# A change to a kernel

A Trainium2 kernel in raw Bass. Each change is traced through the code before it is run; then its result is given, and at the end why.

## The inputs

The reference program's inputs, by name, type and shape:

~~~text
x: float32 [16, 512, 512]
ctx_1024: float32 [16, 120, 512]
cond_1024: float32 [16, 512]
L0_xcond_Wq: float32 [512, 512]
L0_xcond_bq: float32 [512]
L0_xcond_Wkv: float32 [512, 1024]
L0_xcond_bkv: float32 [1024]
L0_xcond_Wp: float32 [512, 512]
L0_xcond_bp: float32 [512]
L0_xcond_Wss_q: float32 [512, 1024]
L0_xcond_bss_q: float32 [1024]
L0_xcond_Wss_kv: float32 [512, 1024]
L0_xcond_bss_kv: float32 [1024]
~~~

## The kernel

This version passes the check below.

~~~python
import concourse.bass as bass
from concourse import mybir
from contextlib import ExitStack
def adaln_cross_attention_kernel(
    nc: bass.Bass,
    x: bass.AP,
    ctx_kv: bass.AP,
    cond: bass.AP,
    Wq: bass.AP,
    bq: bass.AP,
    Wkv: bass.AP,
    bkv: bass.AP,
    Wp: bass.AP,
    bp: bass.AP,
    Wss_q: bass.AP,
    bss_q: bass.AP,
    Wss_kv: bass.AP,
    bss_kv: bass.AP,
    out: bass.AP,
):
    f32, f32r = mybir.dt.float32, mybir.dt.float32r
    ALU, ACT, AX = mybir.AluOpType, mybir.ActivationFunctionType, mybir.AxisListType
    P = 128
    NB, L, D = x.shape
    KV = ctx_kv.shape[1]
    NH = 16
    DH = D // NH
    NC = D // P
    NT = L // P
    HG = P // DH
    EPS = 1e-5
    SCALE = float(DH) ** -0.5
    UNITS = NB * NC
    PAIR = 2 * NC
    GB = 4
    NG = NB // GB
    GN = GB * KV
    KS = 3 * DH + 1
    CT = 32
    TN = 2 * D * CT // P
    Q_AHEAD, XT_AHEAD, OUT_BEHIND = 2, 7, 6
    HI, LO = 0, 1
    PASSES = ((HI, HI), (HI, LO), (LO, HI))
    X_AHEAD = XT_AHEAD + 2
    assert NC == NT == HG == 4 and 3 * DH == 96
    x_tiles = x.rearrange("b (t p) n -> (b t) p n", p=P)
    out_tiles = out.rearrange("b (t p) n -> (b t) p n", p=P)
    k_scratch = nc.dram_tensor("k_scratch", [NC, HG, 3 * DH, 1 + NB, KV], f32, kind="Internal").ap()[:, :, :, 1:, :]
    v_scratch = nc.dram_tensor("v_scratch", [NB, KV, D], f32, kind="Internal").ap()
    ctx = ExitStack()
    with ctx:
        def sb(name, shape, dt=f32, where=ctx):
            return where.enter_context(nc.sbuf_tensor(name, shape, dt))
        def sem(name):
            return ctx.enter_context(nc.semaphore(name))
        with ExitStack() as early:
            wss = [sb("wss_kv", [P, NC, 2 * D], f32, early), sb("wss_q", [P, NC, 2 * D], f32, early)]
        xT = sb("xT", [P, 2, 2, NC, L], f32r)
        wq = sb("wq", [P, 2, NC, D], f32r)
        wp = sb("wp", [P, 2, NC, D], f32r)
        outT = sb("outT", [P, 2, 2 * NC, L], f32r)
        stack = sb("stack", [P, 2, 2, HG, L], f32r)
        qT = sb("qT", [P, 2, 2, 2, L], f32r)
        xin = sb("xin", [P, NT, D])
        xres = sb("xres", [P, 4, D])
        h = sb("h", [P, NT, D])
        probs = sb("probs", [P, HG, L])
        onorm = sb("onorm", [P, 2, L])
        rsum = sb("rsum", [P, L])
        xaff = sb("xaff", [P, 2, L])
        kst = sb("kst", [P, 2, HG, KV], f32r)
        kh = sb("kh", [P, 2, KV], f32r)
        kbd = sb("kbd", [P, 2, HG, KV], f32r)
        vt = sb("vt", [P, 2, D])
        bp_bc = sb("bp_bc", [P, D])
        ident = sb("ident", [P, P])
        ones = sb("ones", [P, DH])
        headmask = sb("headmask", [P, HG])
        minus_half = sb("minus_half", [P, 4])
        eps4 = sb("eps4", [P, 4])
        vecrows = sb("vecrows", [24, P])
        vecs = sb("vecs", [P, 24])
        csT = sb("csT", [P, NC, CT])
        aff = [sb("aff_kv", [P, 2 * NC, NB]), sb("aff_q", [P, 2 * NC, NB])]
        one_zero = sb("one_zero", [P, 2 * NC])
        affb = sb("affb", [P, 2, 2 * NC])
        bst = sb("bst", [P, 4, 6])
        mv = sb("mv", [P, 2, 4, 2])
        rstd = sb("rstd", [P, 2, 4])
        mneg = sb("mneg", [P, HG, NT], f32r)
        mT = sb("mT", [HG * NT, 2, P], f32r)
        def wk(hl, k):
            return outT[:, hl, k, :]
        def wv(hl, k):
            return outT[:, hl, NC + k, :]
        def ctxT(g, hl, k):
            return stack[:, g % 2, hl, k, 0:GN]
        def ctx_aff(g, k):
            return (onorm if g == 0 and k >= 2 else xaff)[:, k % 2, 0:GN]
        def kout(c, hl):
            return qT[:, c // 2, c % 2, hl, 0:GN]
        hctx, cin = probs[0:KV], xres[0:KV]
        staging = (xin, h)
        crow, cexp = vt[0:NB, 0, :], vt[0:NB, 1, :]
        csilu, bv_bc = xaff[0:NB, 0, :], rsum
        def f(ap):
            return ap.bitcast(f32)
        table_rows = vt[:, 1, 0:TN]
        S = ctx.enter_context(nc.psum_tensor("S", [P, 4, 512], f32))
        pA = ctx.enter_context(nc.psum_tensor("pA", [P, 512], f32))
        pB = ctx.enter_context(nc.psum_tensor("pB", [P, 512], f32))
        pV = ctx.enter_context(nc.psum_tensor("pV", [P, 512], f32))
        pD = ctx.enter_context(nc.psum_tensor("pD", [P, 512], f32))
        def kv_bank(g, n):
            return (pA, pB, pV, pD)[n % 4] if g < NG - 1 else (pV, pD)[n % 2]
        def kv_wait(eng, g, n):
            back = 4 if g < NG - 1 else 2
            if g * (NC + GB) + n + 1 > back:
                eng.wait_ge(s_kvout, g * (NC + GB) + n + 1 - back)
        table_bank = (pB[:, 0:TN], S[:, 0, 0:TN])
        tableT_bank = (pV[:, 0:TN], S[:, 3, 0:TN])
        s_wss = [sem("s_wss_kv_in"), sem("s_wss_q_in")]
        s_cond, s_vecrows, s_bv, s_bp = sem("s_cond_in"), sem("s_vecrows_in"), sem("s_bv_in"), sem("s_bp_in")
        s_win = [sem(f"s_weight_in{n}") for n in range(4)]
        s_ctx = sem("s_ctx_in")
        s_const, s_ident, s_mask = sem("s_const"), sem("s_ident"), sem("s_mask")
        s_cexp, s_cden, s_crec, s_silu = sem("s_cexp"), sem("s_cden"), sem("s_crec"), sem("s_silu")
        s_early, s_earlyc = sem("s_early_transposed"), sem("s_early_copied")
        s_ss, s_ssc, s_sst, s_ssb = sem("s_ss"), sem("s_ss_copied"), sem("s_ss_transposed"), sem("s_ss_biased")
        s_whi, s_wlo = sem("s_weight_hi"), sem("s_weight_lo")
        s_cst, s_cag, s_cve, s_crs = sem("s_ctx_stats"), sem("s_ctx_aggr"), sem("s_ctx_vareps"), sem("s_ctx_rstd")
        s_hctx = sem("s_ctx_normalised")
        s_ct, s_ctm, s_ctb, s_cthi, s_ctlo = (sem("s_ctxT"), sem("s_ctxT_scaled"), sem("s_ctxT_biased"),
                                              sem("s_ctxT_hi"), sem("s_ctxT_lo"))
        s_kv, s_kvout, s_khi = sem("s_kv_product"), sem("s_kv_evacuated"), sem("s_k_hi")
        s_kst_out = [sem(f"s_k_stored{c}") for c in range(NC)]
        s_v_out = [sem("s_v_stored0"), sem("s_v_stored1")]
        s_x = sem("s_x_in")
        s_xres = [sem(f"s_xres_in{n}") for n in range(4)]
        s_store = [sem(f"s_y_stored{n}") for n in range(4)]
        s_kst = [sem("s_kst_in0"), sem("s_kst_in1")]
        s_kh = [sem("s_kh_in0"), sem("s_kh_in1")]
        s_v = [sem("s_v_in0"), sem("s_v_in1")]
        s_qst = [sem("s_qstack_in0"), sem("s_qstack_in1")]
        s_mst = [sem("s_mstack_in0"), sem("s_mstack_in1")]
        (u_qproj, u_qhi, u_qlo, u_kbd, u_smax, u_mneg, u_mt, u_mtc, u_st, u_exp, u_av, u_lnsum, u_rsum, u_rerr, u_scaled,
         u_onorm, u_ohi, u_olo, u_out, u_resb, u_y, u_xt, u_xaff, u_xlo) = (sem("u_" + n) for n in (
            "qproj qhi qlo kbd smax mneg mt mtcopied st exp av lnsum rsum rerr scaled onorm outhi outlo out "
            "resbiased y xt xaff xlo").split())
        b_stats, b_aggr, b_vareps, b_rstd, b_h, b_aff = (sem("b_" + n) for n in
                                                         "stats aggr vareps rstd h aff".split())
        block = ctx.enter_context(nc.Block())
        XT0 = -XT_AHEAD
        class Step:
            def __init__(self, i, k):
                self.i, self.k = i, k
                self.static = isinstance(i, int)
            def has(self, d):
                return not self.static or 0 <= PAIR * self.i + self.k + d < UNITS
            def unit(self, d):
                return self.i * PAIR + (self.k + d)
            def batch(self, d):
                return self.i * 2 + (self.k + d) // NC
            def chunk(self, d):
                return (self.k + d) % NC
            def wait(self, eng, s, d, per=1, base=0):
                if not self.static:
                    eng.wait_ge(s, self.i * (PAIR * per) + ((self.k + d + 1) * per + base))
                    return
                n = min(PAIR * self.i + self.k + d + 1, UNITS)
                if n > 0:
                    eng.wait_ge(s, n * per + base)
            def wait_batch(self, eng, s, d, back=0):
                if not self.static:
                    eng.wait_ge(s, self.i * 2 + ((self.k + d) // NC + 1 - back))
                    return
                n = (PAIR * self.i + self.k + d) // NC + 1 - back
                if n > 0:
                    eng.wait_ge(s, n)
            def wait_units_of_batch(self, eng, s, d, back=0):
                if not self.static:
                    eng.wait_ge(s, self.i * PAIR + ((self.k + d) // NC + 1 - back) * NC)
                    return
                n = ((PAIR * self.i + self.k + d) // NC + 1 - back) * NC
                if n > 0:
                    eng.wait_ge(s, n)
            def wait_ring(self, eng, sems, d, dmas=1):
                m = len(sems)
                s = sems[(self.k + d) % m]
                if not self.static:
                    eng.wait_ge(s, self.i * (PAIR // m * 16 * dmas) + ((self.k + d) // m + 1) * 16 * dmas)
                    return
                n = (PAIR * self.i + self.k + d) // m + 1
                if n > 0:
                    eng.wait_ge(s, n * 16 * dmas)
            def wait_pair(self, eng, sems, d, dmas):
                m = (self.k + d) // 2
                n = PAIR // 4 * self.i + m // 2 + 1
                if not self.static or n > 0:
                    eng.wait_ge(sems[m % 2], n * (16 * dmas))
            def wait_batch_dma(self, eng, sems, d):
                bk = (self.k + d) // NC
                if not self.static:
                    eng.wait_ge(sems[bk % 2], self.i * 16 + (bk // 2 + 1) * 16)
                    return
                eng.wait_ge(sems[bk % 2], ((2 * self.i + bk) // 2 + 1) * 16)
        def out_bank(t):
            return pA if t.static and not t.has(0) and t.k % 2 else pB
        def steps(eng, step, first=-X_AHEAD):
            for k in range(first, PAIR - 1):
                step(Step(0, k))
            with eng.Fori(1, NB // 2 - 1) as i:
                for k in range(-1, PAIR - 1):
                    step(Step(i, k))
            for k in range(-1, PAIR + OUT_BEHIND):
                step(Step(NB // 2 - 1, k))
        @block.sync
        def _(sp):
            sp.dma_start(crow, cond).then_inc(s_cond, 16)
            sp.dma_start(cin, ctx_kv[0:GB].rearrange("b t n -> t b n")).then_inc(s_ctx, 16)
            sp.dma_start(wss[0][:, :, :], Wss_kv.rearrange("(k p) n -> p k n", p=P)).then_inc(s_wss[0], 16)
            for row, src in ((0, bss_kv), (8, bss_q), (16, bq), (20, bkv[0:D])):
                n = src.shape[0] // P
                sp.dma_start(vecrows[row:row + n, :], src.rearrange("(a n) -> a n", n=P)).then_inc(s_vecrows, 16)
            weights = [Wkv[:, 0:D], Wkv[:, D:2 * D], Wq, Wp]
            for n in range(2):
                sp.dma_start(staging[n][:, :, :], weights[n].rearrange("(k p) n -> p k n", p=P)).then_inc(s_win[n], 16)
            sp.dma_start(bv_bc[:, :], bkv[D:2 * D].rearrange("(a n) -> a n", a=1).broadcast_to([P, D])).then_inc(s_bv, 16)
            sp.wait_ge(s_hctx, 1)
            sp.dma_start(cin, ctx_kv[GB:2 * GB].rearrange("b t n -> t b n")).then_inc(s_ctx, 16)
            for n in range(2, 4):
                sp.wait_ge(s_whi, n - 1)
                sp.wait_ge(s_wlo, n - 1)
                sp.dma_start(staging[n - 2][:, :, :], weights[n].rearrange("(k p) n -> p k n", p=P)).then_inc(s_win[n], 16)
            def step(t):
                d = X_AHEAD
                if t.chunk(d) == 0 and t.has(d):
                    if t.static and PAIR * t.i + t.k + d == 0:
                        sp.wait_ge(s_whi, 4)
                        sp.wait_ge(s_wlo, 4)
                    t.wait_batch(sp, b_h, d, back=1)
                    sp.dma_start(xin[:, :, :], x[bass.ds(t.batch(d), 1)].rearrange("a (t p) n -> p (a t) n", p=P))\
                      .then_inc(s_x, 16)
                if t.static and PAIR * t.i + t.k == 2:
                    for c in range(NC):
                        sp.wait_ge(s_kst_out[c], 16 * 3 * NG)
                    for par in range(2):
                        sp.wait_ge(s_v_out[par], 16 * NG * GB // 2)
                if t.has(2):
                    t.wait(sp, u_kbd, 0)
                    sp.dma_start(f(kh[:, t.k % 2, :]), k_scratch[t.chunk(2), :, 0:DH, bass.ds(t.batch(2), 1), :])\
                      .then_inc(s_kh[t.k % 2], 16)
                if t.has(1):
                    par = (t.k + 1) % 2
                    t.wait(sp, u_st, -1)
                    sp.dma_start(f(kst[0:3 * DH, par]),
                                 k_scratch[t.chunk(1), :, :, bass.ds(t.batch(1), 1), :]
                                 .rearrange("j r b n -> r j (b n)")).then_inc(s_kst[par], 16)
                q = Q_AHEAD
                if t.has(q) and (t.k + q) % 2:
                    par = ((t.k + q) // 2) % 2
                    t.wait(sp, u_qlo, q)
                    for s, hl in enumerate((HI, HI, LO)):
                        for j in range(HG):
                            sp.dma_start(f(stack[DH * s:DH * (s + 1), par, :, j, :]),
                                         f(qT[DH * j:DH * (j + 1), par, :, hl, :])).then_inc(s_qst[par], 16)
                if t.chunk(1) == 0 and t.has(1):
                    t.wait_units_of_batch(sp, u_av, 1, back=2)
                    par = ((t.k + 1) // NC) % 2
                    sp.dma_start(vt[0:KV, par, :], v_scratch[bass.ds(t.batch(1), 1)].rearrange("a t n -> (a t) n"))\
                      .then_inc(s_v[par], 16)
                if t.has(-OUT_BEHIND):
                    t.wait(sp, u_y, -OUT_BEHIND)
                    slot = (t.k - OUT_BEHIND) % 4
                    sp.dma_start(out_tiles[bass.ds(t.unit(-OUT_BEHIND), 1)].rearrange("a p n -> (a p) n"),
                                 xres[:, slot, :]).then_inc(s_store[slot], 16)
                if t.has(-3):
                    if not (t.static and PAIR * t.i + t.k - 3 < 4):
                        t.wait_ring(sp, s_store, -7)
                    slot = (t.k - 3) % 4
                    sp.dma_start(xres[:, slot, :],
                                 x_tiles[bass.ds(t.unit(-3), 1)].rearrange("a p n -> (a p) n")).then_inc(s_xres[slot], 16)
            for g in range(NG):
                if g == NG - 2:
                    step(Step(0, -X_AHEAD))
                    step(Step(0, XT0 - 1))
                if g == NG - 1:
                    for k in range(XT0, XT0 + 3):
                        step(Step(0, k))
                for c in range(NC):
                    sp.wait_ge(s_kvout, g * (NC + GB) + (c + 1))
                    for s, hl in enumerate((HI, LO, HI)):
                        sp.dma_start(k_scratch[c, :, DH * s:DH * (s + 1), g * GB:(g + 1) * GB, :], f(kout(c, hl)))\
                          .then_inc(s_kst_out[c], 16)
                if g == NG - 1:
                    for k in range(XT0 + 3, -1):
                        step(Step(0, k))
                if g + 2 < NG:
                    sp.wait_ge(s_hctx, g + 2)
                    sp.dma_start(cin, ctx_kv[(g + 2) * GB:(g + 3) * GB].rearrange("b t n -> t b n")).then_inc(s_ctx, 16)
                for b in range(GB):
                    sp.wait_ge(s_kvout, g * (NC + GB) + (NC + b + 1))
                    sp.dma_start(v_scratch[g * GB + b], onorm[0:KV, b % 2, :]).then_inc(s_v_out[b % 2], 16)
                    if g == NG - 1 and b == GB - 2:
                        step(Step(0, -1))
                if g == 0:
                    sp.dma_start(wss[1][:, :, :], Wss_q.rearrange("(k p) n -> p k n", p=P)).then_inc(s_wss[1], 16)
                    sp.dma_start(bp_bc[:, :], bp.rearrange("(a n) -> a n", a=1).broadcast_to([P, D])).then_inc(s_bp, 16)
            steps(sp, step, 0)
            for s in s_store:
                sp.wait_ge(s, 16 * UNITS // 4)
        @block.gpsimd
        def _(pool):
            gp = nc.gpsimd
            gp.memset(ident[:, :], 0.0).then_inc(s_ident, 1)
            pool.wait_ge(s_ident, 1)
            gp.affine_select(out=ident[:, :], in_=ident[:, :], compare_op=ALU.not_equal, fill=1.0, base=0,
                             pattern=[[-1, P]], channel_multiplier=1).then_inc(s_ident, 1)
            pool.wait_ge(s_ident, 2)
            gp.memset(headmask[:, :], 1.0).then_inc(s_mask, 1)
            pool.wait_ge(s_mask, 1)
            gp.affine_select(out=headmask[:, :], in_=headmask[:, :], compare_op=ALU.is_ge, fill=0.0, base=0,
                             pattern=[[-DH, HG]], channel_multiplier=1).then_inc(s_mask, 1)
            pool.wait_ge(s_mask, 2)
            gp.affine_select(out=headmask[:, :], in_=headmask[:, :], compare_op=ALU.is_ge, fill=0.0, base=DH - 1,
                             pattern=[[DH, HG]], channel_multiplier=-1).then_inc(s_mask, 1)
            pool.wait_ge(s_mask, 3)
            pool.wait_ge(s_const, 1)
            def rstd_of_x(t):
                if t.has(XT_AHEAD + 1) and t.chunk(XT_AHEAD + 1) == 0:
                    par = ((t.k + XT_AHEAD + 1) // NC) % 2
                    t.wait_batch(pool, b_aggr, XT_AHEAD + 1)
                    gp.tensor_tensor(rstd[:, par, :], mv[:, par, :, 1], eps4[:, :], ALU.add).then_inc(b_vareps, 1)
                    t.wait_batch(pool, b_vareps, XT_AHEAD + 1)
                    gp.tensor_tensor(rstd[:, par, :], rstd[:, par, :], minus_half[:, :], ALU.pow).then_inc(b_rstd, 1)
            def step(t):
                if not t.has(0):
                    rstd_of_x(t)
                if t.has(1):
                    par = (t.k + 1) % 2
                    t.wait_ring(pool, s_kh, 1)
                    t.wait(pool, u_smax, -1)
                    gp.tensor_tensor(kbd[:, par],
                                     f(kh[:, par, :]).rearrange("p (a n) -> p a n", a=1).broadcast_to([P, HG, KV]),
                                     headmask[:, :].rearrange("p (j a) -> p j a", a=1).broadcast_to([P, HG, KV]),
                                     ALU.mult).then_inc(u_kbd, 1)
                w = XT_AHEAD - 1
                if t.has(w):
                    par, k = ((t.k + w) // NC) % 2, t.chunk(w)
                    t.wait(pool, u_xaff, w)
                    gp.tensor_tensor(xT[:, LO, par, k, :], xaff[:, (t.k + w) % 2, :], f(xT[:, HI, par, k, :]),
                                     ALU.subtract).then_inc(u_xlo, 1)
                if t.has(-2):
                    t.wait(pool, u_ohi, -2)
                    gp.tensor_tensor(outT[:, LO, (t.k - 2) % (2 * NC), :], onorm[:, t.k % 2, :],
                                     f(outT[:, HI, (t.k - 2) % (2 * NC), :]), ALU.subtract).then_inc(u_olo, 1)
                if t.has(0):
                    rstd_of_x(t)
                if t.has(-5):
                    slot = (t.k - 5) % 4
                    t.wait_ring(pool, s_xres, -5)
                    gp.tensor_tensor(xres[:, slot, :], xres[:, slot, :], bp_bc[:, :], ALU.add).then_inc(u_resb, 1)
            for g in range(NG):
                pool.wait_ge(s_cag, g + 1)
                gp.tensor_tensor(rstd[0:KV, 0, :], mv[0:KV, 0, :, 1], eps4[0:KV, :], ALU.add).then_inc(s_cve, 1)
                pool.wait_ge(s_cve, g + 1)
                gp.tensor_tensor(rstd[0:KV, 0, :], rstd[0:KV, 0, :], minus_half[0:KV, :], ALU.pow).then_inc(s_crs, 1)
                if g == NG - 1:
                    step(Step(0, XT0 - 1))
                for k in range(NC):
                    pool.wait_ge(s_cthi, g * NC + (k + 1))
                    gp.tensor_tensor(ctxT(g, LO, k), ctx_aff(g, k), f(ctxT(g, HI, k)), ALU.subtract)\
                      .then_inc(s_ctlo, 1)
            pool.wait_ge(s_bp, 16)
            steps(pool, step, XT0)
        @block.scalar
        def _(act):
            sc = nc.scalar
            sc.preload_act_table_set("natural_log_exp_and_others")
            act.wait_ge(s_cond, 16)
            sc.activation(cexp, crow, ACT.Exp, scale=-1.0).then_inc(s_cexp, 1)
            weights = [outT[:, HI, 0:NC], outT[:, HI, NC:2 * NC], wq[:, HI], wp[:, HI]]
            def weight_hi(n):
                act.wait_ge(s_win[n], 16)
                sc.activation(weights[n], staging[n % 2][:, :, :], ACT.Copy).then_inc(s_whi, 1)
            def ctx_hi(g):
                for k in range(NC):
                    act.wait_ge(s_ctb, g * NC + (k + 1))
                    if k == 0 and g >= 2:
                        act.wait_ge(s_kv, (g - 1) * (NC + GB))
                    sc.activation(ctxT(g, HI, k), ctx_aff(g, k), ACT.Copy).then_inc(s_cthi, 1)
            def step(t):
                q = Q_AHEAD
                if t.static and PAIR * t.i + t.k + q == 0:
                    for c in range(NC):
                        act.wait_ge(s_kst_out[c], 16 * 3 * NG)
                if t.has(q):
                    t.wait(act, u_qproj, q)
                    t.wait(act, u_smax, q - 4)
                    t.wait_pair(act, s_qst, q - 4, 3 * HG)
                    sc.activation(qT[:, ((t.k + q) // 2) % 2, t.k % 2, HI, :], pA[:, :], ACT.Identity,
                                  bias=vecs[:, 16 + t.chunk(q):17 + t.chunk(q)]).then_inc(u_qhi, 1)
                if t.has(-1):
                    t.wait(act, u_st, -1)
                    t.wait(act, u_av, -2)
                    sc.activation(probs[0:KV, :, :], S[0:KV, :, :], ACT.Exp, scale=SCALE).then_inc(u_exp, 1)
                if t.has(0):
                    t.wait(act, u_mtc, 0)
                    t.wait(act, u_st, -2)
                    act.dma_start(f(stack[3 * DH:KS, (t.k // 2) % 2, t.k % 2]), f(mT[:, t.k % 2, :]))\
                       .then_inc(s_mst[t.k % 2], 16)
                if t.has(-2):
                    t.wait(act, u_onorm, -2)
                    t.wait(act, u_out, -7)
                    sc.activation(outT[:, HI, (t.k - 2) % (2 * NC), :], onorm[:, t.k % 2, :], ACT.Copy)\
                      .then_inc(u_ohi, 1)
                if t.has(-1):
                    t.wait(act, u_av, -1)
                    t.wait(act, u_onorm, -2)
                    sc.activation(rsum[:, :], pD[:, :], ACT.Ln).then_inc(u_lnsum, 1)
                    t.wait(act, u_lnsum, -1)
                    sc.activation(rsum[:, :], rsum[:, :], ACT.Exp, scale=-1.0).then_inc(u_rsum, 1)
                w = XT_AHEAD
                if t.has(w):
                    par, k = ((t.k + w) // NC) % 2, t.chunk(w)
                    t.wait(act, u_xt, w)
                    t.wait_batch(act, b_aff, w)
                    t.wait_units_of_batch(act, u_qproj, w, back=2)
                    t.wait(act, u_xlo, w - 2)
                    for dst in (xT[:, HI, par, k, :], xaff[:, (t.k + w) % 2, :]):
                        last = sc.activation(dst, pB[:, :], ACT.Identity, bias=affb[:, par, NC + k:NC + k + 1],
                                             scale=affb[:, par, k:k + 1])
                    last.then_inc(u_xaff, 1)
            weight_hi(0)
            ctx_hi(0)
            weight_hi(1)
            for g in range(NG):
                for c in range(NC):
                    act.wait_ge(s_kv, g * (NC + GB) + (c + 1))
                    if g > 0:
                        act.wait_ge(s_kst_out[c], g * 48)
                    sc.activation(kout(c, HI), kv_bank(g, c)[:, 0:GN], ACT.Identity, bias=vecs[:, 20 + c:21 + c])\
                      .then_inc(s_khi, 1)
                    if g == NG - 1:
                        step(Step(0, XT0 + c))
                if g + 1 < NG:
                    ctx_hi(g + 1)
                if g == 0:
                    weight_hi(2)
                    weight_hi(3)
            steps(act, step, XT0 + NC)
        @block.vector
        def _(dve):
            ve = nc.vector
            ve.memset(minus_half[:, :], -0.5)
            ve.memset(eps4[:, :], EPS)
            ve.memset(one_zero[:, 0:NC], 1.0)
            ve.memset(one_zero[:, NC:2 * NC], 0.0)
            ve.memset(csT[:, :, :], 0.0)
            for par in range(2):
                ve.memset(f(kst[3 * DH:KS, par]), 1.0)
            ve.memset(ones[:, :], 1.0).then_inc(s_const, 1)
            dve.wait_ge(s_cexp, 1)
            ve.tensor_scalar(cexp, cexp, 1.0, None, ALU.add).then_inc(s_cden, 1)
            dve.wait_ge(s_cden, 1)
            ve.reciprocal(cexp, cexp).then_inc(s_crec, 1)
            dve.wait_ge(s_crec, 1)
            ve.tensor_tensor(csilu, crow, cexp, ALU.mult).then_inc(s_silu, 1)
            dve.wait_ge(s_early, 1)
            ve.tensor_copy(csT[:, :, 0:NB], pA[:, 0:NC * NB].rearrange("p (k b) -> p k b", k=NC))\
              .then_inc(s_earlyc, 1)
            lo = [outT[:, LO, 0:NC], outT[:, LO, NC:2 * NC], wq[:, LO], wp[:, LO]]
            hi = [outT[:, HI, 0:NC], outT[:, HI, NC:2 * NC], wq[:, HI], wp[:, HI]]
            def split_weight(n):
                dve.wait_ge(s_whi, n + 1)
                ve.tensor_tensor(lo[n], staging[n % 2][:, :, :], f(hi[n]), ALU.subtract).then_inc(s_wlo, 1)
            def table_copy(n):
                dve.wait_ge(s_ss, n + 1)
                ve.tensor_copy(table_rows, table_bank[n]).then_inc(s_ssc, 1)
            def table(n):
                dve.wait_ge(s_sst, n + 1)
                for i in range(2):
                    last = ve.tensor_tensor(aff[n][:, i:2 * NC:2, :],
                                            tableT_bank[n][:, i * P:(i + 1) * P].rearrange("p (j b) -> p j b", b=CT)[:, :, 0:NB],
                                            vecs[:, 8 * n + i:8 * n + 8:2].rearrange("p (m a) -> p m a", a=1)
                                            .broadcast_to([P, NC, NB]), ALU.add)
                last.then_inc(s_ssb, 1)
            def ctx_stats(g):
                dve.wait_ge(s_ctx, g * 16 + 16)
                for b in range(GB):
                    last = ve.bn_stats(bst[0:KV, b, :], cin[:, b, :])
                last.then_inc(s_cst, 1)
                dve.wait_ge(s_cst, g + 1)
                for b in range(GB):
                    last = ve.bn_aggr(mv[0:KV, 0, b, :], bst[0:KV, b, :])
                last.then_inc(s_cag, 1)
            def ctx_normalise(g):
                dve.wait_ge(s_crs, g + 1)
                if g > 0:
                    dve.wait_ge(s_ct, g * NC)
                for b in range(GB):
                    last = ve.tensor_scalar(hctx[:, b, :], cin[:, b, :], mv[0:KV, 0, b, 0:1], rstd[0:KV, 0, b:b + 1],
                                            ALU.subtract, ALU.mult)
                last.then_inc(s_hctx, 1)
            def ctx_scale(g, k):
                n = g * NC + k
                dve.wait_ge(s_ct, n + 1)
                if g > 0:
                    dve.wait_ge(s_ctlo, n - 1)
                scale, bias = (aff[0][:, m, g * GB:(g + 1) * GB].rearrange("p (b a) -> p b a", a=1)
                               .broadcast_to([P, GB, KV]) for m in (k, NC + k))
                t3 = ctx_aff(g, k).rearrange("p (b t) -> p b t", b=GB)
                ve.tensor_tensor(t3, S[:, k, 0:GN].rearrange("p (b t) -> p b t", b=GB), scale, ALU.mult)\
                  .then_inc(s_ctm, 1)
                dve.wait_ge(s_ctm, n + 1)
                ve.tensor_tensor(t3, t3, bias, ALU.add).then_inc(s_ctb, 1)
            def k_lo(g, c):
                dve.wait_ge(s_khi, g * NC + (c + 1))
                ve.scalar_tensor_tensor(out=kout(c, LO), in0=kv_bank(g, c)[:, 0:GN], scalar=vecs[:, 20 + c:21 + c],
                                        in1=f(kout(c, HI)), op0=ALU.add, op1=ALU.subtract).then_inc(s_kvout, 1)
            def v_out(g, b):
                dve.wait_ge(s_kv, g * (NC + GB) + (NC + b + 1))
                if g * GB + b >= 2:
                    dve.wait_ge(s_v_out[b % 2], g * 32 + (b // 2) * 16)
                ve.tensor_tensor(onorm[0:KV, b % 2, :], kv_bank(g, NC + b)[0:KV, :], bv_bc[0:KV, :], ALU.add).then_inc(s_kvout, 1)
            def step(t):
                if t.has(0):
                    t.wait(dve, u_smax, 0)
                    t.wait(dve, u_mt, -1)
                    ve.tensor_reduce(out=mneg[:, :, :].rearrange("p j t -> p t j"),
                                     in_=S[:, :, 0:HG * KV].rearrange("p t (j n) -> p t j n", j=HG),
                                     axis=AX.X, op=ALU.max, negate=True).then_inc(u_mneg, 1)
                if t.has(-2):
                    t.wait(dve, u_rsum, -2)
                    t.wait(dve, u_olo, -4)
                    ve.tensor_tensor(onorm[:, t.k % 2, :], pD[:, :], rsum[:, :], ALU.mult).then_inc(u_rerr, 1)
                    ve.tensor_tensor(rsum[:, :], pV[:, :], rsum[:, :], ALU.mult).then_inc(u_scaled, 1)
                    t.wait(dve, u_scaled, -2)
                    ve.scalar_tensor_tensor(out=onorm[:, t.k % 2, :], in0=onorm[:, t.k % 2, :], scalar=2.0,
                                            in1=rsum[:, :], op0=ALU.subtract, op1=ALU.mult,
                                            reverse0=True).then_inc(u_onorm, 1)
                if t.has(0):
                    t.wait(dve, u_mt, 0)
                    t.wait_ring(dve, s_mst, -2)
                    ve.tensor_copy(mT[:, t.k % 2, :], pD[0:HG * NT, 0:P]).then_inc(u_mtc, 1)
                q = Q_AHEAD
                if t.has(q):
                    qu, c = qT[:, ((t.k + q) // 2) % 2, t.k % 2], t.chunk(q)
                    t.wait(dve, u_qhi, q)
                    ve.scalar_tensor_tensor(out=qu[:, LO, :], in0=pA[:, :], scalar=vecs[:, 16 + c:17 + c],
                                            in1=f(qu[:, HI, :]), op0=ALU.add, op1=ALU.subtract).then_inc(u_qlo, 1)
                d = XT_AHEAD
                to_normalise, par = t.has(d) and t.chunk(d) == 0, ((t.k + d) // NC) % 2
                def normalise(tiles):
                    for tt in tiles:
                        last = ve.tensor_scalar(h[:, tt, :], xin[:, tt, :], mv[:, par, tt, 0:1],
                                                rstd[:, par, tt:tt + 1], ALU.subtract, ALU.mult)
                    return last
                if to_normalise:
                    t.wait_batch(dve, b_rstd, d)
                    t.wait(dve, u_xt, d - 1)
                    normalise(range(NT // 2))
                new, npar = t.has(d + 1) and t.chunk(d + 1) == 0, ((t.k + d + 1) // NC) % 2
                def stats(tiles):
                    for tt in tiles:
                        last = ve.bn_stats(bst[:, tt, :], xin[:, tt, :])
                    return last
                if new:
                    if t.static:
                        dve.wait_ge(s_x, 16 * ((PAIR * t.i + t.k + d + 1) // NC + 1))
                    else:
                        dve.wait_ge(s_x, t.i * 32 + 16 * ((t.k + d + 1) // NC + 1))
                    stats(range(NT // 2))
                if t.has(-OUT_BEHIND):
                    slot = (t.k - OUT_BEHIND) % 4
                    t.wait(dve, u_out, -OUT_BEHIND)
                    t.wait(dve, u_resb, -OUT_BEHIND)
                    ve.tensor_tensor(xres[:, slot, :], out_bank(t)[:, :], xres[:, slot, :], ALU.add).then_inc(u_y, 1)
                if to_normalise:
                    normalise(range(NT // 2, NT)).then_inc(b_h, 1)
                if new:
                    stats(range(NT // 2, NT)).then_inc(b_stats, 1)
                    t.wait_batch(dve, b_stats, d + 1)
                    t.wait_units_of_batch(dve, u_xaff, d + 1, back=2)
                    ve.tensor_tensor(affb[:, npar, :], one_zero[:, :],
                                     aff[1][:, :, bass.ds(t.batch(d + 1), 1)].rearrange("p c a -> p (c a)"), ALU.add)\
                      .then_inc(b_aff, 1)
                    for tt in range(NT):
                        last = ve.bn_aggr(mv[:, npar, tt, :], bst[:, tt, :])
                    last.then_inc(b_aggr, 1)
            ctx_stats(0)
            ctx_normalise(0)
            table_copy(0)
            dve.wait_ge(s_early, 2)
            ve.tensor_scalar(vecs[:, 0:NC], pA[:, 256:256 + NC], 1.0, None, ALU.add)
            ve.tensor_copy(vecs[:, NC:], pA[:, 256 + NC:256 + 24]).then_inc(s_earlyc, 1)
            split_weight(0)
            dve.wait_ge(s_earlyc, 2)
            table(0)
            dve.wait_ge(s_ssb, 1)
            ctx_scale(0, 0)
            ctx_scale(0, 1)
            ctx_scale(0, 2)
            ctx_scale(0, 3)
            ctx_stats(1)
            split_weight(1)
            dve.wait_ge(s_bv, 16)
            for g in range(NG):
                if g + 1 < NG:
                    k_lo(g, 0)
                    k_lo(g, 1)
                    if g == NG - 2:
                        table_copy(1)
                    ctx_normalise(g + 1)
                    k_lo(g, 2)
                    k_lo(g, 3)
                    if g == NG - 2:
                        table(1)
                        step(Step(0, XT0 - 1))
                    ctx_scale(g + 1, 0)
                    for k in range(NC):
                        if k + 1 < NC:
                            ctx_scale(g + 1, k + 1)
                        v_out(g, k)
                        if k == 2 and g + 2 < NG:
                            ctx_stats(g + 2)
                else:
                    for c in range(NC):
                        if c == 0:
                            step(Step(0, XT0))
                        k_lo(g, c)
                        if c == 1:
                            for k in range(XT0 + 1, XT0 + NC):
                                step(Step(0, k))
                    step(Step(0, XT0 + NC))
                    for b in range(GB):
                        v_out(g, b)
                        if b > 0:
                            step(Step(0, XT0 + NC + b))
                if g < 2:
                    split_weight(2 + g)
            steps(dve, step, XT0 + NC + GB)
        @block.tensor
        def _(pe):
            te = nc.tensor
            pe.wait_ge(s_ident, 2)
            pe.wait_ge(s_const, 1)
            pe.wait_ge(s_silu, 1)
            for k in range(NC):
                last = te.transpose(pA[:, k * NB:(k + 1) * NB], csilu[:, k * P:(k + 1) * P], ident[0:NB, 0:NB])
            last.then_inc(s_early, 1)
            pe.wait_ge(s_earlyc, 1)
            def table(n):
                pe.wait_ge(s_wss[n], 16)
                for k in range(NC):
                    for j in range(P // CT):
                        last = te.matmul(table_bank[n][CT * j:CT * (j + 1), :], csT[:, k, :],
                                         wss[n][:, k, TN * j:TN * (j + 1)], start=(k == 0), stop=(k == NC - 1))
                last.then_inc(s_ss, 1)
            def table_transposed(n):
                pe.wait_ge(s_ssc, n + 1)
                for i in range(TN // P):
                    last = te.transpose(tableT_bank[n][:, i * P:(i + 1) * P], table_rows[:, i * P:(i + 1) * P], ident[:, :])
                last.then_inc(s_sst, 1)
            def ctx_transposed(g):
                pe.wait_ge(s_hctx, g + 1)
                for k in range(NC):
                    if g > 0:
                        pe.wait_ge(s_ctm, (g - 1) * NC + (k + 1))
                    if g == NG - 1 and k == NC - 1:
                        pe.wait_ge(s_ssb, 2)
                    for b in range(GB):
                        last = te.transpose(S[:, k, b * KV:(b + 1) * KV], hctx[:, b, k * P:(k + 1) * P],
                                            ident[0:KV, 0:KV])
                    last.then_inc(s_ct, 1)
            def k_product(g, c):
                if g == 0:
                    pe.wait_ge(s_wlo, 1)
                kv_wait(pe, g, c)
                n = 0
                for k in range(NC):
                    if c == 0:
                        pe.wait_ge(s_ctlo, g * NC + (k + 1))
                    for wl, xl in PASSES:
                        last = te.matmul(kv_bank(g, c)[:, 0:GN], wk(wl, k)[:, c * P:(c + 1) * P], ctxT(g, xl, k),
                                         start=(n == 0), stop=(n == 3 * NC - 1))
                        n += 1
                last.then_inc(s_kv, 1)
            def v_product(g, b):
                if g == 0:
                    pe.wait_ge(s_wlo, 2)
                kv_wait(pe, g, NC + b)
                n = 0
                for k in range(NC):
                    for xl, wl in PASSES:
                        last = te.matmul(kv_bank(g, NC + b)[0:KV, :], ctxT(g, xl, k)[:, b * KV:(b + 1) * KV], wv(wl, k),
                                         start=(n == 0), stop=(n == 3 * NC - 1))
                        n += 1
                last.then_inc(s_kv, 1)
            def scores(t):
                if t.has(-1):
                    par = (t.k - 1) % 2
                    t.wait_ring(pe, s_kst, -1)
                    t.wait_pair(pe, s_qst, -1, 3 * HG)
                    t.wait_ring(pe, s_mst, -1)
                    t.wait(pe, u_mneg, 0)
                    for j in range(HG):
                        last = te.matmul(S[0:KV, j, :], kst[0:KS, par, j, :], stack[0:KS, ((t.k - 1) // 2) % 2, par, j, :],
                                         start=True, stop=True)
                    last.then_inc(u_st, 1)
            def output(t):
                if t.has(-OUT_BEHIND):
                    tt, half = t.chunk(-OUT_BEHIND), ((t.k - OUT_BEHIND) // NC) % 2 * NC
                    t.wait(pe, u_xaff, XT_AHEAD - 1)
                    if not t.has(XT_AHEAD - 1):
                        t.wait(pe, u_y, -OUT_BEHIND - (1 if t.has(-1) else 2))
                    if out_bank(t) is pA:
                        t.wait(pe, u_qlo, Q_AHEAD)
                    n = 0
                    for k in range(NC):
                        if tt == 0:
                            t.wait(pe, u_olo, k - OUT_BEHIND)
                        for xl, wl in PASSES:
                            last = te.matmul(out_bank(t)[:, :], outT[:, xl, half + k, tt * P:(tt + 1) * P], wp[:, wl, k, :],
                                             start=(n == 0), stop=(n == 3 * NC - 1))
                            n += 1
                    last.then_inc(u_out, 1)
            def maxima_transposed(t):
                if t.has(0):
                    t.wait(pe, u_mneg, 0)
                    t.wait(pe, u_rerr, -2)
                    if t.static and PAIR * t.i + t.k == 0:
                        pe.wait_ge(s_kvout, NG * (NC + GB))
                    te.transpose(pD[0:HG * NT, 0:P], f(mneg[:, :, :]).rearrange("p j t -> p (j t)"), ident[:, :])\
                      .then_inc(u_mt, 1)
            def values(t):
                if t.has(-1):
                    bpar, c = ((t.k - 1) // NC) % 2, t.chunk(-1)
                    t.wait(pe, u_exp, -1)
                    t.wait_batch_dma(pe, s_v, -1)
                    t.wait(pe, u_onorm, -2)
                    t.wait(pe, u_mtc, 0)
                    for j in range(HG):
                        te.matmul(pV[DH * j:DH * (j + 1), :], vt[0:KV, bpar, (c * HG + j) * DH:(c * HG + j + 1) * DH],
                                  probs[0:KV, j, :], start=True, stop=True)
                    for j in range(HG):
                        last = te.matmul(pD[DH * j:DH * (j + 1), :], ones[0:KV, :], probs[0:KV, j, :],
                                         start=True, stop=True)
                    last.then_inc(u_av, 1)
            def x_transposed(t):
                w = XT_AHEAD
                if t.has(w):
                    k = t.chunk(w)
                    if k == 0:
                        t.wait_batch(pe, b_h, w)
                    t.wait(pe, u_y, -OUT_BEHIND)
                    t.wait(pe, u_xaff, w - 1)
                    for tt in range(NT):
                        last = te.transpose(pB[:, tt * P:(tt + 1) * P], h[:, tt, k * P:(k + 1) * P], ident[:, :])
                    last.then_inc(u_xt, 1)
            def step(t):
                if t.has(0):
                    par = t.k % 2
                    t.wait(pe, u_qhi, 0)
                    t.wait(pe, u_kbd, 0)
                    t.wait(pe, u_exp, -2)
                    for tt in range(NT):
                        last = te.matmul(S[:, tt, 0:HG * KV], qT[:, (t.k // 2) % 2, par, HI, tt * P:(tt + 1) * P],
                                         kbd[:, par].rearrange("p j n -> p (j n)"), start=True, stop=True)
                    last.then_inc(u_smax, 1)
                q = Q_AHEAD
                if t.has(q):
                    c, bpar = t.chunk(q), ((t.k + q) // NC) % 2
                    t.wait(pe, u_qlo, q - 1)
                    if t.static and PAIR * t.i + t.k + q == 0:
                        pe.wait_ge(s_wlo, 4)
                    n = 0
                    for k in range(NC):
                        if c == 0:
                            t.wait(pe, u_xlo, q + k)
                        for wl, xl in PASSES:
                            last = te.matmul(pA[:, :], wq[:, wl, k, c * P:(c + 1) * P], xT[:, xl, bpar, k, :],
                                             start=(n == 0), stop=(n == 3 * NC - 1))
                            n += 1
                    last.then_inc(u_qproj, 1)
                if t.has(0) and not t.has(Q_AHEAD):
                    output(t)
                    scores(t)
                    maxima_transposed(t)
                else:
                    scores(t)
                    maxima_transposed(t)
                    output(t)
                if t.has(-OUT_BEHIND) or t.chunk(XT_AHEAD) == 0:
                    values(t)
                    x_transposed(t)
                else:
                    x_transposed(t)
                    values(t)
            table(0)
            pe.wait_ge(s_vecrows, 64)
            te.transpose(pA[:, 256:256 + 24], vecrows[:, :], ident[0:24, 0:24]).then_inc(s_early, 1)
            ctx_transposed(0)
            table_transposed(0)
            for g in range(NG):
                for c in range(NC):
                    k_product(g, c)
                    if g == NG - 2 and c == 1:
                        table(1)
                    if g == NG - 1:
                        step(Step(0, XT0 + c))
                if g == NG - 2:
                    table_transposed(1)
                if g + 1 < NG:
                    ctx_transposed(g + 1)
                for b in range(GB):
                    v_product(g, b)
                    if g == NG - 1:
                        step(Step(0, XT0 + NC + b))
            steps(pe, step, XT0 + NC + GB)
_INS = ["x", "ctx_1024", "cond_1024", "L0_xcond_Wq", "L0_xcond_bq", "L0_xcond_Wkv", "L0_xcond_bkv", "L0_xcond_Wp",
        "L0_xcond_bp", "L0_xcond_Wss_q", "L0_xcond_bss_q", "L0_xcond_Wss_kv", "L0_xcond_bss_kv"]
_OUT = ((16, 512, 512), "float32")
def kernel(**inputs):
    import numpy as _np
    import concourse.bacc as _bacc
    from concourse import mybir as _mybir
    from concourse.bass_utils import run_bass_kernel_spmd as _run
    nc = _bacc.Bacc("TRN2", target_bir_lowering=False, num_devices=1)
    arrays, args = {}, []
    for name in _INS:
        a = _np.ascontiguousarray(inputs[name])
        arrays[f"in_{name}_dram"] = a
        args.append(nc.dram_tensor(f"in_{name}_dram", a.shape, _mybir.dt.from_np(a.dtype), kind="ExternalInput").ap())
    shape, dtype = _OUT
    args.append(nc.dram_tensor("out_0_dram", shape, _mybir.dt.from_np(_np.dtype(dtype)), kind="ExternalOutput").ap())
    adaln_cross_attention_kernel(nc, *args)
    r = _run(nc, [arrays], core_ids=[0])
    return r.results[0]["out_0_dram"]
~~~

## The check

Each version is built for the chip and then run in the instruction-level simulator with its race detector on. The run must end, and the outputs must be finite and agree with the reference within bounds. A version can fail by a data race, a semaphore race, a deadlock, NaN or inf, wrong values, a read of memory that it has not written, or a refusal by the build. The simulator fills memory that was never written with NaN and refuses most reads of bytes that still belong to an earlier tile. The race detector takes semaphore waits and drains, with what follows from them, as order. Queue order serves between TensorE's matmuls and transposes, except in the row-tile case below; on another engine it does not order a compute instruction's write after an earlier compute instruction's read, whatever the distance. It also counts as data races, when nothing orders them, two engines on one PSUM bank and 32-partition quadrant, reads included; two matmuls from different row tiles of one tiling mode into one bank and quadrant; and two Pool instructions in which different Q7 cores both read or both write the same 16 partitions, the cores being counted from each operand's start partition. A wait on an engine's compute instruction covers its earlier compute instructions. Most reads of SBUF or PSUM bytes last written under another tensor's name are refused, padding included.

## Change 1, to the kernel above

~~~diff
--- before.py
+++ after.py
@@ -112,11 +112,11 @@
         pV = ctx.enter_context(nc.psum_tensor("pV", [P, 512], f32))
         pD = ctx.enter_context(nc.psum_tensor("pD", [P, 512], f32))
         def kv_bank(g, n):
-            return (pA, pB, pV, pD)[n % 4] if g < NG - 1 else (pV, pD)[n % 2]
+            return (pA, pB, pV, pD)[n % 4] if g < NG - 1 else (pD, pV)[n % 2]
         def kv_wait(eng, g, n):
-            back = 4 if g < NG - 1 else 2
-            if g * (NC + GB) + n + 1 > back:
-                eng.wait_ge(s_kvout, g * (NC + GB) + n + 1 - back)
+            n = n - 3 if g < NG - 1 else max(n - 1, 0)
+            if g * (NC + GB) + n > 0:
+                eng.wait_ge(s_kvout, g * (NC + GB) + n)
         table_bank = (pB[:, 0:TN], S[:, 0, 0:TN])
         tableT_bank = (pV[:, 0:TN], S[:, 3, 0:TN])
         s_wss = [sem("s_wss_kv_in"), sem("s_wss_q_in")]
@@ -299,14 +299,15 @@
                     sp.wait_ge(s_hctx, g + 2)
                     sp.dma_start(cin, ctx_kv[(g + 2) * GB:(g + 3) * GB].rearrange("b t n -> t b n")).then_inc(s_ctx, 16)
                 for b in range(GB):
+                    if g == NG - 1 and b == GB - 1:
+                        step(Step(0, -1))
+                        step(Step(0, 0))
                     sp.wait_ge(s_kvout, g * (NC + GB) + (NC + b + 1))
                     sp.dma_start(v_scratch[g * GB + b], onorm[0:KV, b % 2, :]).then_inc(s_v_out[b % 2], 16)
-                    if g == NG - 1 and b == GB - 2:
-                        step(Step(0, -1))
                 if g == 0:
                     sp.dma_start(wss[1][:, :, :], Wss_q.rearrange("(k p) n -> p k n", p=P)).then_inc(s_wss[1], 16)
                     sp.dma_start(bp_bc[:, :], bp.rearrange("(a n) -> a n", a=1).broadcast_to([P, D])).then_inc(s_bp, 16)
-            steps(sp, step, 0)
+            steps(sp, step, 1)
             for s in s_store:
                 sp.wait_ge(s, 16 * UNITS // 4)
         @block.gpsimd
@@ -633,10 +634,12 @@
                             for k in range(XT0 + 1, XT0 + NC):
                                 step(Step(0, k))
                     step(Step(0, XT0 + NC))
-                    for b in range(GB):
+                    for b in range(GB - 1):
                         v_out(g, b)
                         if b > 0:
                             step(Step(0, XT0 + NC + b))
+                    step(Step(0, 0))
+                    v_out(g, GB - 1)
                 if g < 2:
                     split_weight(2 + g)
             steps(dve, step, XT0 + NC + GB)
@@ -730,7 +733,7 @@
                     t.wait(pe, u_mneg, 0)
                     t.wait(pe, u_rerr, -2)
                     if t.static and PAIR * t.i + t.k == 0:
-                        pe.wait_ge(s_kvout, NG * (NC + GB))
+                        pe.wait_ge(s_kvout, NG * (NC + GB) - 1)
                     te.transpose(pD[0:HG * NT, 0:P], f(mneg[:, :, :]).rearrange("p j t -> p (j t)"), ident[:, :])\
                       .then_inc(u_mt, 1)
             def values(t):
@@ -740,6 +743,8 @@
                     t.wait_batch_dma(pe, s_v, -1)
                     t.wait(pe, u_onorm, -2)
                     t.wait(pe, u_mtc, 0)
+                    if t.static and PAIR * t.i + t.k - 1 == 0:
+                        pe.wait_ge(s_kvout, NG * (NC + GB))
                     for j in range(HG):
                         te.matmul(pV[DH * j:DH * (j + 1), :], vt[0:KV, bpar, (c * HG + j) * DH:(c * HG + j + 1) * DH],
                                   probs[0:KV, j, :], start=True, stop=True)
@@ -814,8 +819,10 @@
                 if g + 1 < NG:
                     ctx_transposed(g + 1)
                 for b in range(GB):
+                    if g == NG - 1 and b == GB - 1:
+                        step(Step(0, 0))
                     v_product(g, b)
-                    if g == NG - 1:
+                    if g == NG - 1 and b < GB - 1:
                         step(Step(0, XT0 + NC + b))
             steps(pe, step, XT0 + NC + GB)
 _INS = ["x", "ctx_1024", "cond_1024", "L0_xcond_Wq", "L0_xcond_bq", "L0_xcond_Wkv", "L0_xcond_bkv", "L0_xcond_Wp",
~~~

### Trace

1. The hunks, in order.
 - `kv_bank`: for g = NG-1 the banks become `(pD, pV)[n % 2]`.
 - `kv_wait`: for g < 3 the target is g*8+n-3; for g = 3 it is 24+max(n-1,0). The semaphore is `s_kvout`.
 - sync: `step(Step(0,-1))` and `step(Step(0,0))` sit before the wait and store of b = 3 in the last group; `steps(sp, step, 1)` follows. Buffers: `kh`, `kst`, `xin`, `stack`, `vt`, `onorm`.
 - vector: `step(Step(0,0))` runs before `v_out(3,3)`.
 - tensor `maxima_transposed`: the wait falls from 32 to 31.
 - tensor `values`: a new wait for `s_kvout` 32 at unit 0.
 - tensor main loop: `step(Step(0,0))` runs before `v_product(3,3)`, and steps -3..-1 stay at b = 0..2.

2. Constants: NB=16, NC=GB=NG=4, PAIR=8, NC+GB=8, UNITS=64, XT0=-7. For g < 3 the old wait was g*8+n+1-4, the same number as g*8+n-3, and the guard against zero is equivalent. Nothing changes there.

3. Banks in the last group: n = 0..7 takes pD,pV,pD,pV,pD,pV,pD,pV. In g = 2, pV was n=2,6 and pD was n=3,7.
 - n=0 (pD) needs the evacuation of g=2, n=7, count 24; the wait is 24.
 - n=1 (pV) needs count 23; the wait is 24.
 - n=2 needs 25; the wait is 25.
 - n=4 needs 27; the wait is 27.
 - n=7 (pV) needs n=5 out, count 30; the wait is 30.
 ACT also reads a K bank, but `k_lo` waits on `s_khi` before it increments `s_kvout`, so the count covers both readers.

4. Can n=0 waiting for 24 block? Count 24 is `v_out(2,3)`, which needs `s_kv` 24 from `v_product(2,3)`, issued earlier on PE. DVE runs `v_out(2,3)` before anything that needs `k_product(3,0)`. No cycle.

5. Step lists.
 - PE: -7..-4 in the K loop, -3,-2,-1 at b=0..2, 0 before b=3, then `steps(pe, step, 1)`.
 - DVE: -8, -7..-3, -2 (b=1), -1 (b=2), 0, `v_out(3,3)`, then 1.
 - SP: up to -2, then -1, 0, then 1.
 No step is lost or doubled.

6. PE step 0 and DVE step 0, with `v_out(3,3)` still open.
 - PE `u_smax` 1 needs `u_qhi` 1 and `u_kbd` 1.
 - DVE reduces S and gives `u_mneg` 1.
 - PE then waits for `s_kvout` 31, which is `v_out(3,2)`, earlier on DVE.
 - The transpose writes pD, whose last product was n=6, evacuated at exactly 31. The old bank order would have left n=7 there; the swap makes 31 sufficient.
 - DVE copies pD into `mT`, while `v_product(3,3)` writes pV, another bank.
 - The next pD write, in PE step 1, waits for `u_mneg` 2, which DVE issues after that copy.

7. Remaining waits of DVE step 0.
 - `u_qhi` 3 comes from ACT step 0 after `u_qproj` 3. PE produces that in step 0, after `u_qlo` 2 from DVE step -1.
 - `s_x` 48 is the batch 2 load, issued in SP step -1.
 - `u_xaff` 4 is long met.
 PE's `x_transposed` needs `u_xaff` 7, from ACT step -1. None needs `v_out(3,3)`.

8. Can SP hang? SP step -1 follows the store of b=2 and waits for `u_qlo` 2 (DVE step -1) and `b_h` 2 (DVE step -3). SP step 0 waits for `u_kbd` 1. Pool makes it at the head of its step -1, from `s_kh[0]` 16, loaded in SP step -2; pool's preceding step needs `u_xaff` 5, from ACT step -3 after PE step -3. SP then waits for 32, given by `v_out(3,3)`, whose own `s_v_out[1]` target is 96+16=112, the store of b=1 in g=3. Closed.

9. Data read early by SP step 0. It loads `kh[:,0]` for unit 2 and `kst[0:96,1]` for unit 1, both from batch 0 of `k_scratch`, written in g=0. ACT waited on `s_kst_out[c]` before reusing `kout`, and SP's later `s_kvout` waits follow from that. The WAR on `kh[:,0]` is covered by `u_kbd` 1. `kst` slot 1 has no earlier reader.

10. Who overwrites pV and `rsum` while `v_out(3,3)` reads them? `bv_bc` is `rsum`. PE `values` for unit 0, step 1, now has `pe.wait_ge(s_kvout, NG * (NC + GB))` before it writes pV. ACT's Ln into `rsum` waits for `u_av` 1, which follows. DVE's write of `rsum` in step 2 waits for `u_rsum` 1. All three are behind 32. DVE reaches `v_out(3,3)` before step 1, and PE issued its product before step 1, so the new wait can be met.

11. `onorm[:,1]`: the store of b=3 reads it, and DVE step 3 overwrites it (unit 1). Only SP step 2 waits for `s_v_out[1]` 128, and DVE step 3 does not depend on anything issued after that wait. Before the change, the `kst` load of unit 1 followed the store on the SP queue; now it precedes it. Does another link remain? SP step 1 issues the `kh` load of unit 3 after the store. Pool makes kbd 4 from it, PE gives `u_smax` 4, and DVE step 3 begins by waiting for that. The Trainium skill's page on DMA states that within one queue of one engine, when a later descriptor completes, an earlier one has finished reading. That gives the order per shared engine. The `kh` source has an outer dimension of 4, so that load may use fewer engines than the store. This link is thinner than the old one. The store of b=2 against step 2 keeps its old followers (`kst` of unit 0 and the rest).

12. Correction of scope for step 11: the printed check does not say how same-queue DMA reads are ordered. The kernel before the change also had no semaphore path from either last store to these `onorm` writes, so it too rests on later DMAs of that queue. In time the store is several units ahead of DVE step 3, so wrong values are not expected.

13. Weighing. Bank swap, counts, step lists and waits fit together, with no cycle and no new operand kind. The riskiest new accesses are the transpose into pD at count 31, closed by n=6 being pD's last product, and the `onorm[:,1]` reuse, closed by the `kh` load of unit 3 reaching DVE through `u_smax` 4. The version is expected to pass, with a data race on `onorm` as the remaining doubt.

Verdict before the run: it passes the check (chance of passing: 82 in 100).

### Result

The version failed with a data race.

~~~text
RaceCondition: Single-core race (core 0)
WRITE(onorm) without proper synchronization with prior op READ(onorm) that updates s_v_stored1 to 128, but this WRITE only waited on s_v_stored1 >= 112. The prior op is SDMA packets on HWDGE queue of SP (qSPDynamicHW) engines 0,1,2,3,4,5,6,7,8,9,10,11,12,13,14 (#101 on engine 0).
Prior Instruction I-198 :  SP DMACopy wait:S[s_kv_evacuated]>=32 out=[dt.float32@v_scratch_set+921600:[[512, 120], [1, 512]]] in=[dt.float32@onorm_set+512:[[1024, 120], [1, 512]]] queue=qSPDynamicHW mode=Copy oob_is_err=True cce_op=AluOpType.bypass single_packet=False ant_dge_precooked=True  update:S[s_v_stored1]+=16
Current Instruction I-2116 : DVE TensorTensor wait:S[u_rsum]>=2 out=[dt.float32@onorm_set+512:[[1024, 128], [1, 512]]] in=[dt.float32@pD_set:[[512, 128], [1, 512]], dt.float32@rsum_set:[[512, 128], [1, 512]]] op=AluOpType.mult  update:S[u_rerr]++1
~~~

## Trying a fix

Step 11 found it: the `s_v_stored1` 128 store in the message is the b = 3 read of `onorm[:,1]`, and the write at `u_rsum` 2 is unit 1's in DVE step 3, which knows only 112. The four-way `kh` load cannot cover engines 0 to 14; DVE needs count 128.

~~~diff
--- before.py
+++ after.py
@@ -535,4 +535,6 @@
                     t.wait(dve, u_rsum, -2)
                     t.wait(dve, u_olo, -4)
+                    if t.static and PAIR * t.i + t.k == 3:
+                        dve.wait_ge(s_v_out[1], 16 * NG * GB // 2)
                     ve.tensor_tensor(onorm[:, t.k % 2, :], pD[:, :], rsum[:, :], ALU.mult).then_inc(u_rerr, 1)
                     ve.tensor_tensor(rsum[:, :], pV[:, :], rsum[:, :], ALU.mult).then_inc(u_scaled, 1)
~~~

Eight stores raise `s_v_out[1]` to exactly 128, so the wait covers every engine's read before unit 1's first write. SP issues the last store before step 1 and needs only `v_out(3,3)`, which DVE runs earlier, so no cycle arises. Slot 0 keeps the 96-row `kst` load of unit 0 behind its b = 2 store. The remaining risk is a different race hidden by this one, though the bank and `rsum` orders recount cleanly. Chance of passing: 88 in 100.

The patched version passed the check.

The run confirms that DVE's wait for all eight slot 1 stores removes the reported race and brings no deadlock; the patched version was not run on a chip. The patch cures the fault. It gives up any overlap of the last store's completion with DVE's unit 1 write. Issuing that store before SP's `step(Step(0, 0))` would also bring back the old follower, but would undo that part of the change; no run tested it.

## Why change 1 failed

Within one queue of one DMA engine, a later packet's write proves that an earlier packet's read is over, and nothing is ordered across engines. The Trainium skill's DMA page gives the rule for k. Before the change, the `kst` load of unit 1 followed the store; its 96 rows run on 16 engines, and `scores` waits for it. The change issues that load ahead of the store, so only the `kh` load of unit 3 follows the store and reaches DVE before its write. On a chip the store could pick up attention values for `v_scratch`'s last batch; unlikely by timing, not run.

The trace in hindsight. Step 11 found the right pair and wrote that the load "may use fewer engines than the store", but never computed it: outer sizes 4 and 128 give 4 engines, against 15 for 120 partitions. Step 13 nevertheless called the reuse "closed by the `kh` load of unit 3 reaching DVE through `u_smax` 4", which closes engines 0 to 3 at most.

Step 12 drew a false comfort from the earlier kernel, which "too rests on later DMAs of that queue". The two covers are not equal, and step 11 had already noted that the `kst` load of unit 1 moved ahead of the store.

Step 12 also used "several units ahead" as support, though distance in time is no order for the race check. The other slot holds: the b = 2 store is still followed by the 16-engine `kst` load of unit 0, so only slot 1 lost its cover. The patched version passed with a wait for slot 1 alone.

To carry over. When a DMA is moved later past other DMAs on SP's or ACT's queue, find which later DMA's completion used to prove its source read, and compute k for both: a follower on 4 engines does not cover a store on 15. Where no later DMA of that queue that runs on all of the store's engines is known complete before the overwrite, a compute engine that overwrites all of an SP store's source, as DVE does here, needs the store's own full semaphore count, directly or through another engine that waited for it.
